# A change to a kernel

A Trainium2 kernel in raw Bass. Each change is traced through the code before it is run; then its result is given, and at the end why.

## The inputs

From the reference program:

~~~python
kernel_name = 'mk_prb_d1_jaxref_r4_4ffff2'
~~~

The reference program's inputs, by name, type and shape:

~~~text
L0_attn_x: float32 [16, 512, 256]
L0_attn_log_lambda: float32 [64]
L0_attn_B_w: float32 [64, 256]
L0_attn_C_w: float32 [256, 64]
L0_attn_D_skip: float32 [256]
L0_attn_ssm_norm_w: float32 [256]
L0_attn_ffn_norm_w: float32 [256]
L0_attn_w1: float32 [688, 256]
L0_attn_w2: float32 [256, 688]
L0_attn_w3: float32 [688, 256]
L0_ffn_gate_w: float32 [32, 256]
L0_ffn_gate_bias: float32 [32]
L0_ffn_w_gate: float32 [32, 128, 256]
L0_ffn_w_up: float32 [32, 128, 256]
L0_ffn_w_down: float32 [32, 256, 128]
L0_ffn_sh_gate: float32 [256, 256]
L0_ffn_sh_up: float32 [256, 256]
L0_ffn_sh_down: float32 [256, 256]
~~~

## The kernel

This version passes the check below. Parts that the changes do not touch are left out, as marked.

~~~python
from contextlib import ExitStack
import concourse.bass as bass
from concourse import mybir
P = 128
F32 = mybir.dt.float32
BF16 = mybir.dt.bfloat16
U32 = mybir.dt.uint32
ALU = mybir.AluOpType
ACT = mybir.ActivationFunctionType
AX_X = mybir.AxisListType.X
ds = bass.ds
D = 256
DC = D // P
N_STATE = 64
D_FF = 688
FT = -(-D_FF // P)
E = 32
NG = 8
EG = E // NG
TOP_GROUPS = 4
K = 8
INNER = 128
SHARED = 256
ROUTE_SCALE = 2.5
LN_EPS = 1e-5
RMS_EPS = 1e-6
WEXP = 3 * D
ROW = D + E
GT = 4
G = GT * P
class Steps:
    def __init__(self, eng, sem):
        self.eng, self.sem, self.n = eng, sem, 0
    def done(self, ins):
        ins.then_inc(self.sem, 1)
        self.n += 1
    def wait(self):
        self.eng.wait_ge(self.sem, self.n)
def build(nc, x, log_lambda, BT, CT, D_skip, ssm_w, ssm_w_col, ffn_w_col, w13T, w2T, gateT, gate_bias, wexp,
          shguT, shdT, out):
    T = x.shape[0]
    NT = T // P
    GROUPS = T // G
    HALVES = 2
    HT = NT // HALVES
    HW = HT * E
    NTILE = HT * K + E
    PAIRS = NTILE // 2
    ALL = HALVES * PAIRS
    NSLOT = NTILE * P
    SPAN = NSLOT + E * P
    TE_C = -(-NTILE // P)
    RING = 4
    CH = FT + SHARED // P
    HALF = CH // 2
    FIRST = 9
    LATE = range(FIRST, GROUPS)
    QUARTER = HT // 4
    assert GROUPS == 16 and NT == 64 and CH == 8 and NTILE % 2 == 0
    sorted_rows = [nc.dram_tensor(f"sorted_rows{h_}", [SPAN, ROW], F32).ap() for h_ in range(HALVES)]
    results = [nc.dram_tensor(f"results{h_}", [NSLOT, D], F32).ap() for h_ in range(HALVES)]
    parts = nc.dram_tensor("parts", [T, D], F32).ap()
    te_dram = nc.dram_tensor("te_dram", [HALVES, 2, P * TE_C], U32).ap()
    with ExitStack() as ctx:
        def sb(name, shape, dt=F32):
            return ctx.enter_context(nc.sbuf_tensor(name, shape, dt))
        def sem(name):
            return ctx.enter_context(nc.semaphore(name))
        def sems(name, n):
            return [sem(f"{name}{j}") for j in range(n)]
        big = sb("big", [P, E * WEXP])
        AT_X = 11264
        AT_ROWS = AT_X + 4 * GT * D
        assert AT_ROWS + HT * ROW == E * WEXP
        xr = [big[:, AT_X + j * GT * D:AT_X + (j + 1) * GT * D].rearrange("p (t d) -> p t d", d=D) for j in range(4)]
        xe = sb("xe", [P, HT * ROW])
        rows_of = [big[:, AT_ROWS:].rearrange("p (t w) -> p t w", w=ROW), xe[:, :].rearrange("p (t w) -> p t w", w=ROW)]
        gathered_at = [xe[:, j * K * D:(j + 1) * K * D].rearrange("p (k d) -> p k d", d=D) for j in range(RING)]
        part_tile = [xe[:, (RING * K + j) * D:(RING * K + j + 1) * D] for j in range(RING)]
        w13 = sb("w13", [P, 2, DC, D_FF])
        w2 = sb("w2", [P, FT, D])
        shgu = sb("shgu", [P, 2, DC, SHARED])
        shd = sb("shd", [P, SHARED // P, D])
        bT = sb("bT", [P, DC, N_STATE])
        cT = sb("cT", [N_STATE, D])
        gT = sb("gT", [P, DC, E])
        skip_w = sb("skip_w", [P, D])
        ssmw_col = sb("ssmw_col", [P, DC])
# ... lines 89 to 94 left out
        before = sb("before", [P, P], BF16)
# ... lines 96 to 98 left out
        rms_eps = sb("rms_eps", [P, 1])
        slots = sb("slots", [P, NT, K], U32)
        te_row = sb("te_row", [1, 2 * HALVES * NTILE], U32)
        te_u = sb("te_u", [P, 2, TE_C], U32)
        bn6 = sb("bn6", [P, 2, GT, 6])
        mv = sb("mv", [P, NT, 2])
        rstd = sb("rstd", [P, NT])
        nmr = sb("nmr", [P, NT])
        rinv = sb("rinv", [P, NT])
        ssz = sb("ssz", [P, GT])
        rz = sb("rz", [P, GT])
        at = [0]
        def scratch(n):
            at[0] += n
            assert at[0] <= AT_X
            return big[:, at[0] - n:at[0]]
        logits = scratch(NT * E)
        scores = scratch(NT * E)
        sc, work, sel, table, wt = (scratch(HW) for _ in range(5))
        masked, slot_t, repl = table, table, work
# ... lines 119 to 136 left out
        def te(a):
            return a.rearrange("p (t e) -> p t e", e=E)
        def scores_of(h):
            return te(scores)[:, h * HT:(h + 1) * HT, :]
        ARENA = 9472
        arena = sb("arena", [P, ARENA])
        at[0] = 0
        def take(n):
            at[0] += n
            assert at[0] <= ARENA
            return arena[:, at[0] - n:at[0]]
# ... lines 148 to 154 left out
        HR = 3
# ... lines 156 to 173 left out
        ps = ctx.enter_context(nc.psum_tensor("ps", [P, 8, 512], F32))
# ... lines 175 to 206 left out
        te_ready = sem("te_ready")
        te_stored = sems("te_stored", HALVES)
        te_loaded = sem("te_loaded")
        xn_ready = sem("xn_ready")
# ... lines 211 to 217 left out
        x1_ready = sem("x1_ready")
        x_used = sem("x_used")
        rms_z_ready = sem("rms_z_ready")
        z_ready = sem("z_ready")
# ... lines 222 to 226 left out
        down_done = sem("down_done")
        part_ready = sem("part_ready")
        part_stored = sems("part_stored", 2)
        scattered = [sems(f"scattered{h_}_", 4) for h_ in range(HALVES)]
        wexp_loaded = sem("wexp_loaded")
        rows_loaded = sems("rows_loaded", RING)
        rposed = sem("rposed")
        rT_ready = sem("rT_ready")
        wgu_ready = sem("wgu_ready")
        egu_ready = sem("egu_ready")
        eg_ready = sem("eg_ready")
        eh_ready = sem("eh_ready")
        ey_ready = sem("ey_ready")
        ey_act = sem("ey_act")
        ey_dve = sem("ey_dve")
        ey_stored = sems("ey_stored", RING)
        gathered = sems("gathered", RING)
        part_loaded = sems("part_loaded", RING)
        summed = sem("summed")
        out_stored = sems("out_stored", RING)
        block = ctx.enter_context(nc.Block())
        CONSTS = 13
        WEXP_LOADS = 1 + 1 + 4
        def f_rows(s):
            return P if s < CH - 1 else D_FF - (FT - 1) * P
        def group_rows(t, g):
            return t[g * G:(g + 1) * G, :].rearrange("(t p) d -> p t d", p=P)
        def xn_of(g):
            if g in LATE:
                return xn_late
            return rows_of[g // 8][:, g % 8 * GT:(g % 8 + 1) * GT, 0:D]
        def x_of(g):
            return xr[g % 4]
        def part_of(g):
            return part_late[g % 3] if g in LATE else part_early[g % 2]
        def pair_rows(of_halves, n):
            at_row = n % PAIRS * 2 * P
            return of_halves[n // PAIRS][at_row:at_row + 2 * P, :].rearrange("(s p) w -> p s w", p=P)
        def combine_after(n):
            return [i for i in range(HT) if PAIRS + 6 + i * 13 // 3 == n]
        def results_stored(eng, pairs):
            for q in range(RING):
                eng.wait_ge(ey_stored[q], 16 * len(range(q, pairs, RING)))
        def scattered_all(eng, half):
            for j in range(4):
                eng.wait_ge(scattered[half][j], 16 * K * QUARTER)
        @block.sync
        def _(sp):
            def load_x(n, g):
                sp.dma_start(xr[n % 4], group_rows(x, g)).then_inc(x_loaded[n % 4], 16)
            def load_x_a0(n):
                if n >= 4:
                    sp.wait_ge(a0_xn_dve, n - 3)
                    sp.wait_ge(a0_xn_act, n - 3)
                load_x(n, n % GROUPS)
            for n in range(8):
                load_x_a0(n)
            for dst, src in ((bT[:, :, :], BT), (ssmw_col[:, :], ssm_w_col),
# ... lines 285 to 293 left out
                sp.dma_start(dst, src).then_inc(consts_loaded, 16)
            for n in range(8, GROUPS + 4):
                load_x_a0(n)
            sp.wait_ge(routing_consts_made, 1)
            for half in range(HALVES):
                sp.dma_start(sorted_rows[half][HT * K * P:NSLOT, :]
                             .rearrange("(t p) w -> p t w", p=P),
                             pad_row.unsqueeze(1).to_broadcast([P, E, ROW])).then_inc(padded[half], 16)
            def store_padding(half, es):
                sp.wait_ge(starts_ready, half + 1)
                sp.wait_ge(padded[half], 16)
                for e in es:
                    start = sp.value_load(pad_starts[half][0:1, e:e + 1], min_val=0, max_val=SPAN - P)
                    sp.dma_start(sorted_rows[half][ds(start, P), :], pad_row).then_inc(padded[half], 16)
            def turn_tile_experts(half):
                sp.wait_ge(te_ready, half + 1)
                sp.dma_start(te_dram[half].rearrange("k (p c) -> p k c", c=TE_C), te_u[:, :, :]
                             ).then_inc(te_stored[half], 16)
                sp.wait_ge(te_stored[half], 16)
                for k in range(2):
                    at_row = (k * HALVES + half) * NTILE
                    sp.dma_start(te_row[:, at_row:at_row + NTILE], te_dram[half, k:k + 1, 0:NTILE]
                                 ).then_inc(te_loaded, 16)
            def load_wexp(lo, hi):
                sp.dma_start(big[:, lo:hi], wexp[:, lo:hi]).then_inc(wexp_loaded, 16)
            def store_part(g):
                sp.wait_ge(part_ready, g + 1)
                sp.dma_start(group_rows(parts, g), part_of(g)).then_inc(part_stored[g % 2], 16)
            store_padding(0, range(E // 2))
            for g in range(FIRST - 1):
                if g + 4 < FIRST:
                    sp.wait_ge(x_used, g + 1)
                    load_x(g + 4, g + 4)
                store_part(g)
                if g == 1:
# ... lines 329 to 333 left out
                if g == 5:
# ... lines 335 to 338 left out
                    load_wexp(0, AT_X)
            sp.wait_ge(x_used, FIRST)
            load_wexp(AT_X, AT_ROWS)
            sp.wait_ge(xposed, FIRST)
            for j in range(4):
                sp.wait_ge(scattered[0][j], 16 * K * QUARTER)
                load_wexp(AT_ROWS + j * QUARTER * ROW, AT_ROWS + (j + 1) * QUARTER * ROW)
            store_part(FIRST - 1)
            def load_rows(n):
                sp.dma_start(rows[n % RING], pair_rows(sorted_rows, n)).then_inc(rows_loaded[n % RING], 16)
            def load_part(i):
                if i >= RING:
                    sp.wait_ge(summed, i - RING + 1)
                sp.dma_start(part_tile[i % RING], parts[i * P:(i + 1) * P, :]).then_inc(part_loaded[i % RING], 16)
            def store_out(i):
                sp.wait_ge(summed, i + 1)
                sp.dma_start(out[i * P:(i + 1) * P, :], gathered_at[i % RING][:, 0, :]).then_inc(out_stored[i % RING], 16)
            sp.wait_ge(zposed, FIRST)
            sp.wait_ge(gu_ready, CH * (FIRST - 1) + 2)
            sp.wait_ge(rms_z_ready, FIRST)
            for n in range(RING):
                load_rows(n)
            for par in range(2):
                sp.wait_ge(part_stored[par], 16 * len(range(par, FIRST, 2)))
            for n in range(ALL):
                sp.wait_ge(ey_act, n + 1)
                sp.wait_ge(ey_dve, n + 1)
                sp.dma_start(pair_rows(results, n), ey[n % RING]).then_inc(ey_stored[n % RING], 16)
                if n + RING == PAIRS:
                    scattered_all(sp, 1)
                if n + RING < ALL:
                    load_rows(n + RING)
                for i in combine_after(n + 6):
                    load_part(i)
                for i in combine_after(n - 2):
                    store_out(i)
            assert not combine_after(ALL - 2) and not combine_after(ALL - 1)
            sp.wait_ge(wgu_ready, ALL)
            for g in range(FIRST, FIRST + 4):
                load_x(g, g)
            for i in range(HT, HT + GT):
                load_part(i)
            for g in LATE:
                for t in range(GT):
                    store_out((g - 1) * GT + t)
                    if t == 2 and g + 4 < GROUPS:
                        sp.wait_ge(x_used, g + 1)
                        load_x(g + 4, g + 4)
            for t in range(GT):
                store_out((GROUPS - 1) * GT + t)
            for q in range(RING):
                sp.wait_ge(out_stored[q], 16 * (NT // RING))
        @block.gpsimd
        def _(pool):
            step = Steps(pool, pool_step)
            step.done(nc.gpsimd.memset(ident[:, :], 0.0))
            step.done(nc.gpsimd.memset(before[:, :], 1.0))
            nc.gpsimd.memset(ones_bf[:, :], 1.0)
            nc.gpsimd.memset(zeros_bf[:, :], 0.0)
            nc.gpsimd.memset(ln_eps[:, :], LN_EPS)
            nc.gpsimd.memset(rms_eps[:, :], RMS_EPS)
            step.wait()
            nc.gpsimd.affine_select(out=ident[:, :], in_=ident[:, :], compare_op=ALU.not_equal, fill=1.0, base=0,
                                    pattern=[[-1, P]], channel_multiplier=1)
            nc.gpsimd.affine_select(out=before[:, :], in_=before[:, :], compare_op=ALU.is_gt, fill=0.0, base=0,
                                    pattern=[[1, P]], channel_multiplier=-1).then_inc(consts_made, 1)
            nc.gpsimd.memset(pad_row, 0.0)
            step.done(nc.gpsimd.memset(restart_et, 1.0))
            nc.gpsimd.iota(tile_u, pattern=[[1, TE_C]], base=0, channel_multiplier=TE_C)
            nc.gpsimd.iota(unused_u, pattern=[[1, E]], base=NTILE, channel_multiplier=0)
            step.wait()
            nc.gpsimd.memset(restart_et.rearrange("p (e t) -> p e t", t=HT)[:, :, 0:1], 0.0
                             ).then_inc(routing_consts_made, 1)
            pool.wait_ge(starts_ready, 1)
            pool.wait_ge(padded[0], 16)
            for e in range(E // 2, E):
                start = pool.value_load(pad_starts[0][0:1, e:e + 1], min_val=0, max_val=SPAN - P)
                pool.dma_start(sorted_rows[0][ds(start, P), :], pad_row).then_inc(padded_by_pool, 16)
            pool.wait_ge(padded_by_pool, 16 * (E // 2))
            pool.wait_ge(padded[0], 16 * (E // 2 + 1))
            for half in range(HALVES):
                if half:
                    pool.wait_ge(padded[1], 16 * (E + 1))
                pool.wait_ge(routing_done, half + 1)
                for t in range(HT):
                    for k in range(K):
                        pool.indirect_dma_start(
                            out=sorted_rows[half],
                            out_offset=bass.IndirectOffsetOnAxis(ap=slots[:, half * HT + t, k:k + 1], axis=0),
                            in_=rows_of[half][:, t, :], in_offset=None).then_inc(scattered[half][t // QUARTER], 16)
            scattered_all(pool, 1)
            for half in range(HALVES):
                results_stored(pool, PAIRS * (half + 1))
                for i in range(half * HT, (half + 1) * HT):
                    if i >= RING:
                        pool.wait_ge(out_stored[i % RING], 16 * (i // RING))
                    for k in range(K):
                        pool.indirect_dma_start(
                            out=gathered_at[i % RING][:, k, :], out_offset=None, in_=results[half],
                            in_offset=bass.IndirectOffsetOnAxis(ap=slots[:, i, k:k + 1], axis=0)
                        ).then_inc(gathered[i % RING], 16)
        @block.scalar
        def _(act):
            step = Steps(act, act_step)
            act.dma_start(gT[:, :, :], gateT).then_inc(router_loaded, 16)
            act.wait_ge(consts_made, 1)
            def a0_std(g):
                act.wait_ge(var_ready, g + 1)
                nc.scalar.activation(rstd[:, g * GT:(g + 1) * GT], mv[:, g * GT:(g + 1) * GT, 1], ACT.Sqrt,
                                     bias=ln_eps[:, :]).then_inc(std_ready, 1)
            def a0_normalise(g):
                act.wait_ge(nmr_ready, g + 1)
                for t in range(GT // 2, GT):
                    i = g * GT + t
                    last = nc.scalar.activation(xn_a0(g)[:, t, :], xr[g % 4][:, t, :],
                                                ACT.Identity, bias=nmr[:, i:i + 1], scale=rstd[:, i:i + 1])
                last.then_inc(a0_xn_act, 1)
            def xn_a0(g):
                return rows_of[g // 8][:, g % 8 * GT:(g % 8 + 1) * GT, 0:D]
            def a0_copy(g):
                act.wait_ge(a0_xposed, g + 1)
                for c in range(DC):
                    last = nc.scalar.activation(a0_xT[g % 2][:, c, :], ps[:, 2 * (g % 2) + c, :], ACT.Copy)
                last.then_inc(a0_xT_ready, 1)
            def a0_copy_products(g):
                act.wait_ge(a0_products_ready, g + 1)
                nc.scalar.activation(a0_lT[g % 2], ps[0:E, 4 + g % 2, :], ACT.Copy).then_inc(a0_lT_ready, 1)
            def a0_keep_logits(g):
                act.wait_ge(a0_logits_ready, g + 1)
                nc.scalar.activation(logits[:, g * GT * E:(g + 1) * GT * E], ps[:, 6 + g % 2, 0:GT * E], ACT.Copy
                                     ).then_inc(logits_kept, 1)
            for g in range(-3, GROUPS):
                if 0 <= g + 2 < GROUPS:
                    a0_normalise(g + 2)
                if 0 <= g + 1 < GROUPS:
                    a0_copy(g + 1)
                if 0 <= g + 3 < GROUPS:
                    a0_std(g + 3)
                if g >= 0:
# ... lines 478 to 483 left out
            def xT_copy(n):
                act.wait_ge(xposed, n + 1)
                for c in range(DC):
                    last = nc.scalar.activation(xT[:, c, :], ps[:, c, :], ACT.Copy)
                last.then_inc(xT_ready, 1)
            def rms_z(n):
                act.wait_ge(x1_ready, n + 1)
                for t in range(GT):
                    last = nc.scalar.activation(z[:, t, :], x1[:, t, :], ACT.Square, accum_out=ssz[:, t:t + 1])
                step.done(last)
                step.wait()
                nc.scalar.activation(ssz[:, :], ssz[:, :], ACT.Sqrt, bias=rms_eps[:, :], scale=1.0 / D
                                     ).then_inc(rms_z_ready, 1)
            def zT_copy(n):
                act.wait_ge(zposed, n + 1)
                for c in range(DC):
                    last = nc.scalar.activation(zT[:, c, :], ps[:, c, :], ACT.Copy)
                last.then_inc(zT_ready, 1)
            def gate_tile(g, s):
                c = CH * g + s
                act.wait_ge(gu_ready, c + 1)
                if c >= 2:
                    act.wait_ge(h_made, c - 1)
                m = f_rows(s)
                nc.scalar.activation(gate[s % 2][0:m, :], ps[0:m, 2 + 2 * (s % 2), :], ACT.Silu
                                     ).then_inc(gate_ready, 1)
            def act_group(g, more):
                for s in range(CH):
                    gate_tile(g, s)
                    if more and s == 1:
                        xT_copy(g + 1)
                    if more and s == 5:
                        rms_z(g + 1)
                if more:
                    zT_copy(g + 1)
            xT_copy(0)
            act.wait_ge(consts_loaded, 16 * CONSTS)
            nc.scalar.activation(lam[:, :], loglam[:, :], ACT.Sigmoid).then_inc(lam_ready, 1)
            act.wait_ge(logits_kept, GROUPS)
            nc.scalar.activation(scores, logits, ACT.Sigmoid).then_inc(scores_ready, 1)
            rms_z(0)
# ... lines 525 to 528 left out
            def load_experts(n):
                act.load(regs[n // 2 % 3], te_row[0:1, HALVES * NTILE + 2 * n:HALVES * NTILE + 2 * n + 4])
            def rT_copy(n):
                act.wait_ge(rposed, n + 1)
                nc.scalar.activation(rT[n % 2], ps[:, n % 2, :], ACT.Copy).then_inc(rT_ready, 1)
            def e_gate(n):
                act.wait_ge(egu_ready, n + 1)
                nc.scalar.activation(
                    eg[n % 2], ps[:, 2 + n % 2, :].rearrange("p (s u i) -> p s u i", s=2, u=2)[:, :, 0, :], ACT.Silu
                ).then_inc(eg_ready, 1)
            def e_out(n):
                e = act.snap(regs[n // 2 % 3][2 * (n % 2)], min_val=0, max_val=E - 1)
                act.wait_ge(ey_ready, n + 1)
                if n >= RING:
                    act.wait_ge(ey_stored[n % RING], 16 * (n // RING))
                nc.scalar.activation(ey[n % RING][:, 0, :], ps[:, 4 + 2 * (n % 2), 0:D], ACT.Copy,
                                     scale=rows[n % RING][:, 0, ds(e + D, 1)]).then_inc(ey_act, 1)
            act.wait_ge(te_loaded, 16 * 2 * HALVES)
            for par in range(2):
                act.wait_ge(part_stored[par], 16 * len(range(par, FIRST, 2)))
            rT_copy(0)
            for n in range(ALL):
# ... lines 551 to 557 left out
            e_out(ALL - 1)
            act.wait_ge(ey_dve, ALL)
            xT_copy(FIRST)
            results_stored(act, ALL)
# ... lines 562 to 566 left out
        def _(dve):
            step = Steps(dve, dve_step)
            tt, tsc = nc.vector.tensor_tensor, nc.vector.tensor_scalar
            def do(ins):
                step.done(ins)
                step.wait()
            def a0_stats(g):
                dve.wait_ge(x_loaded[g % 4], 16 * (g // 4 + 1))
                for t in range(GT):
                    last = nc.vector.bn_stats(bn6[:, g % 2, t, :], xr[g % 4][:, t, :])
                do(last)
                for t in range(GT):
                    last = nc.vector.bn_aggr(mv[:, g * GT + t, :], bn6[:, g % 2, t, :])
                do(last)
                dve.sem_inc(var_ready, 1)
            def normalise(dst, src, g, tiles):
                for t in range(tiles):
                    i = g * GT + t
                    last = tsc(dst[:, t, :], src[:, t, :], rstd[:, i:i + 1], nmr[:, i:i + 1], ALU.mult, ALU.add)
                return last
            def a0_normalise(g):
                of_g = slice(g * GT, (g + 1) * GT)
                dve.wait_ge(std_ready, g + 1)
                do(nc.vector.reciprocal(rstd[:, of_g], rstd[:, of_g]))
                do(nc.vector.scalar_tensor_tensor(nmr[:, of_g], mv[:, of_g, 0], -1.0, rstd[:, of_g],
                                                  ALU.mult, ALU.mult))
                dve.sem_inc(nmr_ready, 1)
                normalise(rows_of[g // 8][:, g % 8 * GT:(g % 8 + 1) * GT, 0:D], xr[g % 4], g, GT // 2
                          ).then_inc(a0_xn_dve, 1)
# ... lines 596 to 600 left out
            def r_pairs(half):
                dve.wait_ge(scores_ready, 1)
                dve.wait_ge(routing_consts_made, 1)
                do(tt(te(sc), scores_of(half), bias_row[:, :].unsqueeze(1).to_broadcast([P, HT, E]), ALU.add))
                v = [sc.rearrange("p (n j) -> p n j", j=EG)[:, :, j] for j in range(EG)]
                tt(hi01, v[0], v[1], ALU.max)
                tt(lo01, v[0], v[1], ALU.min)
                tt(hi23, v[2], v[3], ALU.max)
                do(tt(lo23, v[2], v[3], ALU.min))
            def r_groups():
                tt(gs, hi01, hi23, ALU.max)
                do(tt(lo01, lo01, lo23, ALU.max))
                do(tt(hi01, hi01, hi23, ALU.min))
                do(tt(hi01, hi01, lo01, ALU.max))
                do(tt(gs, gs, hi01, ALU.add))
                for g in range(NG):
                    last = nc.vector.memset(rank_tg[:, :, g:g + 1], float(NG - 1 - g))
                do(last)
            def r_ranks(s):
                do(tt(beats_tg[:, :, 0:NG - s], gs_tg[:, :, 0:NG - s], gs_tg[:, :, s:NG], ALU.is_ge))
                do(tt(rank_tg[:, :, s:NG], rank_tg[:, :, s:NG], beats_tg[:, :, 0:NG - s], ALU.add))
                do(tt(rank_tg[:, :, 0:NG - s], rank_tg[:, :, 0:NG - s], beats_tg[:, :, 0:NG - s], ALU.subtract))
            def r_mask():
                do(tsc(beats, rank, float(TOP_GROUPS), None, ALU.is_lt))
                do(tt(masked.rearrange("p (n j) -> p n j", j=EG), sc.rearrange("p (n j) -> p n j", j=EG),
                      beats.unsqueeze(2).to_broadcast([P, HT * NG, EG]), ALU.mult))
            def r_top8(b):
                for j in range(8):
                    last = nc.vector.max(max8[:, b % 2, j, :], te(masked)[:, 8 * b + j, :])
                do(last)
                for j in range(8):
                    t = 8 * b + j
                    last = nc.vector.match_replace(te(repl)[:, t, :], max8[:, b % 2, j, :], te(masked)[:, t, :], -1e30)
                step.done(last)
            def r_select():
                step.wait()
                tt(sel_et.rearrange("p (e t) -> p t e", t=HT), te(repl), te(masked), ALU.not_equal
                   ).then_inc(sel_et_ready, 1)
                do(tt(sel, repl, masked, ALU.not_equal))
            def r_slots(half, b):
                r = slice(512 * b, 512 * (b + 1))
                counts, ranks = ps[:, 2 + 2 * b, :], ps[:, 3 + 2 * b, :]
                dve.wait_ge(ranks_ready, 2 * half + b + 1)
                do(nc.vector.tensor_tensor_scan(work[:, r], restart_et, counts, 0.0, ALU.mult, ALU.add))
                do(nc.vector.tensor_copy(ne[:, b * 512 // HT:(b + 1) * 512 // HT],
                                         work[:, r].rearrange("p (e t) -> p e t", t=HT)[:, :, HT - 1]))
                do(tt(work[:, r], work[:, r], counts, ALU.subtract))
                step.done(tt(work[:, r], work[:, r], ranks, ALU.add))
                step.wait()
                dve.sem_inc(ranks_used, 1)
            def r_bases(half):
# ... lines 652 to 666 left out
                do(tsc(base, base, float(P), 1.0, ALU.mult, ALU.add))
                tsc(pad_starts[half], full, float(P), None, ALU.mult).then_inc(starts_ready, 1)
            def r_slot_table(half):
                do(tt(te(slot_t).rearrange("p t e -> p e t"), work.rearrange("p (e t) -> p e t", t=HT),
                      base.unsqueeze(2).to_broadcast([P, E, HT]), ALU.add))
                do(tt(slot_t, slot_t, sel, ALU.mult))
                for t in range(HT):
                    last = nc.vector.max(top_slots[:, t * K:(t + 1) * K], te(slot_t)[:, t, :])
                do(last)
                step.done(tsc(slots[:, half * HT:(half + 1) * HT, :].rearrange("p t k -> p (t k)"), top_slots, -1.0,
                              None, ALU.add))
            def r_weights(half):
                do(tt(te(wt), scores_of(half), te(sel), ALU.mult))
                do(nc.vector.tensor_reduce(den, te(wt), AX_X, ALU.add))
                do(tsc(den, den, 1e-20, None, ALU.add))
                do(nc.vector.reciprocal(den, den))
                do(tsc(den, den, ROUTE_SCALE, None, ALU.mult))
                do(tt(rows_of[half][:, :, D:ROW], te(wt), den.unsqueeze(2).to_broadcast([P, HT, E]), ALU.mult))
                dve.sem_inc(routing_done, 1)
            def r_tile_experts(half):
                do(nc.vector.tensor_copy(tile_f, tile_u))
                do(tt(te_cmp, tile_f.unsqueeze(2).to_broadcast([P, TE_C, E]),
                      endt.unsqueeze(1).to_broadcast([P, TE_C, E]), ALU.is_ge))
                do(nc.vector.tensor_reduce(te_f, te_cmp, AX_X, ALU.add))
                do(tsc(te_f, te_f, float(E - 1), None, ALU.min))
                if half:
                    dve.wait_ge(te_stored[half - 1], 16)
                tsc(te_u[:, 0, :], te_f, float(WEXP), None, ALU.mult)
                do(nc.vector.tensor_copy(te_u[:, 1, :], te_f))
                dve.sem_inc(te_ready, 1)
# ... lines 697 to 711 left out
            def route(g, s):
                if g == 0:
                    r_choice(0, s)
                for half, after in ((0, 1), (1, 4)):
                    if g == after and s == 0:
                        r_slot_table(half)
                        r_weights(half)
                    if g == after and s == 1:
                        r_tile_experts(half)
                k = (CH * g + s - 12) // 2
                if 0 <= k < 8 and s % 2 == 0:
                    r_choice(1, k)
            def route_late(g):
                if g in (0, 3):
                    half = g // 3
                    r_slots(half, 0)
                    r_slots(half, 1)
                    r_bases(half)
            def a1_norm(g):
                if g in LATE:
                    dve.wait_ge(x_loaded[g % 4], 16 * ((GROUPS + g) // 4 + 1))
                    normalise(xn_late, x_of(g), g, GT).then_inc(xn_ready, 1)
            def bu_scale(n):
                dve.wait_ge(bu_ready, n + 1)
                tt(bu, ps[:, 0, 0:GT * N_STATE].rearrange("p (t n) -> p t n", n=N_STATE),
                   rinv[:, n * GT:(n + 1) * GT].unsqueeze(2).to_broadcast([P, GT, N_STATE]), ALU.mult
                   ).then_inc(bu_scaled, 1)
            def scan(n):
                dve.wait_ge(buT_ready, n + 1)
                nc.vector.tensor_tensor_scan(hs, lam_b[:, :], ps[0:N_STATE, 1, :], 0.0, ALU.mult, ALU.add
                                             ).then_inc(hs_ready, 1)
            def make_x1(n):
                for t in range(GT):
                    last = nc.vector.scalar_tensor_tensor(z[:, t, :], xn_of(n)[:, t, :],
                                                          rinv[:, n * GT + t:n * GT + t + 1],
                                                          skip_w[:, :], ALU.mult, ALU.mult)
                do(last)
                do(tt(z, z, xn_of(n), ALU.add))
                dve.wait_ge(y_ready, n + 1)
                for b in range(2):
                    last = tt(x1[:, 2 * b:2 * b + 2, :], z[:, 2 * b:2 * b + 2, :],
                              ps[:, b, :].rearrange("p (t d) -> p t d", d=D), ALU.add)
                last.then_inc(x1_ready, 1)
                dve.wait_ge(x1_ready, n + 1)
                dve.wait_ge(x_loaded[n % 4], 16 * ((GROUPS + n) // 4 + 1))
                if 2 <= n < FIRST:
                    dve.wait_ge(part_stored[n % 2], 16 * (n // 2))
                tt(part_of(n), x_of(n), x1, ALU.add).then_inc(x_used, 1)
            def make_z(n):
                dve.wait_ge(rms_z_ready, n + 1)
                do(nc.vector.reciprocal(rz[:, :], ssz[:, :]))
                for t in range(GT):
                    last = tsc(z[:, t, :], x1[:, t, :], rz[:, t:t + 1], None, ALU.mult)
                last.then_inc(z_ready, 1)
            def h_tile(g, s):
                c = CH * g + s
                m = f_rows(s)
                dve.wait_ge(gate_ready, c + 1)
                if c >= HR:
                    dve.wait_ge(down_done, c - HR + 1)
                tt(h[c % HR][0:m, :], gate[s % 2][0:m, :], ps[0:m, 3 + 2 * (s % 2), :], ALU.mult).then_inc(h_made, 1)
            def finish_part(g):
                dve.wait_ge(down_done, CH * (g + 1))
                for b in range(2):
                    last = tt(part_of(g)[:, 2 * b:2 * b + 2, :], part_of(g)[:, 2 * b:2 * b + 2, :],
                              ps[:, 6 + b, :].rearrange("p (t d) -> p t d", d=D), ALU.add)
                step.done(last)
                step.wait()
                dve.sem_inc(part_ready, 1)
            def combine(i):
                y = gathered_at[i % RING]
                dve.wait_ge(gathered[i % RING], 16 * K * (i // RING + 1))
                do(tt(y[:, 0:4, :], y[:, 0:4, :], y[:, 4:8, :], ALU.add))
                do(tt(y[:, 0:2, :], y[:, 0:2, :], y[:, 2:4, :], ALU.add))
                do(tt(y[:, 0, :], y[:, 0, :], y[:, 1, :], ALU.add))
                if i // GT in LATE:
                    rest = part_of(i // GT)[:, i % GT, :]
                else:
                    dve.wait_ge(part_loaded[i % RING], 16 * (i // RING + 1))
                    rest = part_tile[i % RING]
                tt(y[:, 0, :], y[:, 0, :], rest, ALU.add).then_inc(summed, 1)
            def dve_group(g, more):
                if more:
                    a1_norm(g + 1)
                for s in range(CH):
                    h_tile(g, s)
                    if g < FIRST:
                        route(g, s)
                    elif s % 2 == 1:
                        combine((g - 1) * GT + s // 2)
                    if more and s == 2:
                        bu_scale(g + 1)
                    if more and s == 3:
                        scan(g + 1)
                    if more and s == 4:
                        make_x1(g + 1)
                    if more and s == 6:
                        make_z(g + 1)
                finish_part(g)
                if g < FIRST:
                    route_late(g)
            do(tt(rinv[:, :], mv[:, :, 1], rstd[:, :], ALU.mult))
            tt(rinv[:, :], rinv[:, :], rstd[:, :], ALU.mult).then_inc(ms_x_ready, 1)
            dve.wait_ge(consts_loaded, 16 * CONSTS)
            for c in range(DC):
                last = tsc(bT[:, c, :], bT[:, c, :], ssmw_col[:, c:c + 1], None, ALU.mult)
            last.then_inc(bT_folded, 1)
            do(nc.vector.memset(lam_b[:, :], 1.0))
# ... lines 820 to 823 left out
            dve.wait_ge(lam_ready, 1)
            do(tsc(lam_b[:, :], lam_b[:, :], lam[:, :], None, ALU.mult))
            scan(0)
            for c in range(DC):
                for m in range(2):
                    last = tsc(w13[:, m, c, :], w13[:, m, c, :], ffnw_col[:, c:c + 1], None, ALU.mult)
            last.then_inc(w13_folded, 1)
            make_x1(0)
# ... lines 832 to 836 left out
            def load_tables(n):
                dve.load(offsets[n // 2 % 3], te_row[0:1, 2 * n:2 * n + 4])
                dve.load(experts[n // 2 % 3], te_row[0:1, HALVES * NTILE + 2 * n:HALVES * NTILE + 2 * n + 4])
            def copy_weights(n):
                if n >= 2:
                    dve.wait_ge(egu_ready, n - 1)
                for s in range(2):
                    at_w = dve.snap(offsets[n // 2 % 3][2 * (n % 2) + s], min_val=0, max_val=(E - 1) * WEXP)
                    last = nc.vector.tensor_copy(wgu[n % 2][:, s, :], big[:, ds(at_w, 4 * INNER)])
                last.then_inc(wgu_ready, 1)
            def e_hidden(n):
                dve.wait_ge(eg_ready, n + 1)
                if n >= 2:
                    dve.wait_ge(ey_ready, n - 1)
                tt(eh[n % 2], eg[n % 2], ps[:, 2 + n % 2, :].rearrange("p (s u i) -> p s u i", s=2, u=2)[:, :, 1, :],
                   ALU.mult).then_inc(eh_ready, 1)
            def e_out(n):
                e = dve.snap(experts[n // 2 % 3][2 * (n % 2) + 1], min_val=0, max_val=E - 1)
                dve.wait_ge(ey_ready, n + 1)
                if n >= RING:
                    dve.wait_ge(ey_stored[n % RING], 16 * (n // RING))
                tsc(ey[n % RING][:, 1, :], ps[:, 5 + 2 * (n % 2), 0:D], rows[n % RING][:, 1, ds(e + D, 1)], None,
                    ALU.mult).then_inc(ey_dve, 1)
            dve.wait_ge(te_loaded, 16 * 2 * HALVES)
            dve.wait_ge(wexp_loaded, 16 * WEXP_LOADS)
            for par in range(2):
                dve.wait_ge(part_stored[par], 16 * len(range(par, FIRST, 2)))
            load_tables(0)
            copy_weights(0)
            for n in range(ALL):
                if n + 1 < ALL:
                    if n % 2 == 1:
                        load_tables(n + 1)
                    copy_weights(n + 1)
                e_hidden(n)
                if n >= 1:
                    e_out(n - 1)
                for i in combine_after(n):
                    combine(i)
            e_out(ALL - 1)
            dve.wait_ge(ey_act, ALL)
            a1_norm(FIRST)
            bu_scale(FIRST)
            scan(FIRST)
            make_x1(FIRST)
            make_z(FIRST)
            results_stored(dve, ALL)
            for g in LATE:
                dve_group(g, g + 1 < GROUPS)
            for t in range(GT):
                combine((GROUPS - 1) * GT + t)
        @block.tensor
        def _(pe):
            mm, tp = nc.tensor.matmul, nc.tensor.transpose
            def a0_transpose(g):
                pe.wait_ge(a0_xn_dve, g + 1)
                pe.wait_ge(a0_xn_act, g + 1)
                src = rows_of[g // 8][:, g % 8 * GT:(g % 8 + 1) * GT, 0:D]
                for c in range(DC):
                    for t in range(GT):
                        last = tp(ps[:, 2 * (g % 2) + c, t * P:(t + 1) * P], src[:, t, c * P:(c + 1) * P], ident[:, :])
                last.then_inc(a0_xposed, 1)
            def a0_router(g):
                pe.wait_ge(a0_xT_ready, g + 1)
                for c in range(DC):
                    last = mm(ps[0:E, 4 + g % 2, :], gT[:, c, :], a0_xT[g % 2][:, c, :], start=c == 0, stop=c == DC - 1)
                last.then_inc(a0_products_ready, 1)
            def a0_logits(g):
                pe.wait_ge(a0_lT_ready, g + 1)
                if g >= 2:
                    pe.wait_ge(logits_kept, g - 1)
                for t in range(GT):
                    last = tp(ps[:, 6 + g % 2, t * E:(t + 1) * E], a0_lT[g % 2][:, t * P:(t + 1) * P], ident[0:E, 0:E])
                last.then_inc(a0_logits_ready, 1)
            pe.wait_ge(consts_made, 1)
            pe.wait_ge(router_loaded, 16)
            a0_transpose(0)
            for g in range(GROUPS):
                if g + 1 < GROUPS:
                    a0_transpose(g + 1)
                a0_router(g)
                if g >= 1:
                    a0_logits(g - 1)
            a0_logits(GROUPS - 1)
            def rank_product(half, b):
                cols = sel_et[:, 512 * b:512 * (b + 1)]
                mm(ps[:, 2 + 2 * b, :], ones_bf[:, :], cols, start=True, stop=True)
                mm(ps[:, 3 + 2 * b, :], before[:, :], cols, start=True, stop=True).then_inc(ranks_ready, 1)
            def transpose_group(src, posed):
                for c in range(DC):
                    for t in range(GT):
                        last = tp(ps[:, c, t * P:(t + 1) * P], src[:, t, c * P:(c + 1) * P], ident[:, :])
                last.then_inc(posed, 1)
            def transpose_x(n):
                if n in LATE:
                    pe.wait_ge(xn_ready, n - FIRST + 1)
                transpose_group(xn_of(n), xposed)
            def transpose_z(n):
                pe.wait_ge(z_ready, n + 1)
                transpose_group(z, zposed)
            def bu_product(n):
                pe.wait_ge(xT_ready, n + 1)
                for t in range(GT):
                    for c in range(DC):
                        last = mm(ps[:, 0, t * N_STATE:(t + 1) * N_STATE], xT[:, c, t * P:(t + 1) * P],
                                  bT[:, c, :], start=c == 0, stop=c == DC - 1)
                last.then_inc(bu_ready, 1)
            def bu_transpose(n):
                pe.wait_ge(bu_scaled, n + 1)
                for t in range(GT):
                    last = tp(ps[0:N_STATE, 1, t * P:(t + 1) * P], bu[:, t, :], ident[:, :])
                last.then_inc(buT_ready, 1)
            def y_product(n):
                pe.wait_ge(hs_ready, n + 1)
                for t in range(GT):
                    last = mm(ps[:, t // 2, (t % 2) * D:(t % 2 + 1) * D], hs[:, t * P:(t + 1) * P], cT[:, :],
                              start=True, stop=True)
                last.then_inc(y_ready, 1)
# ... lines 955 to 967 left out
            def down_product(g, s):
                c = CH * g + s
                pe.wait_ge(h_made, c + 1)
                if s == 0:
                    if g > 0:
                        pe.wait_ge(part_ready, g)
                    for b in range(2):
                        mm(ps[:, 6 + b, :], zeros_bf[:, :],
# ... lines 976 to 982 left out
            def pe_group(g, more):
# ... lines 984 to 1003 left out
                if g in (0, 3):
# ... lines 1005 to 1007 left out
                    rank_product(g // 3, 1)
            pe.wait_ge(a0_xT_ready, GROUPS)
            transpose_x(0)
            pe.wait_ge(bT_folded, 1)
# ... lines 1012 to 1016 left out
            transpose_z(0)
            pe.wait_ge(logits_kept, GROUPS)
            for g in range(FIRST):
                pe_group(g, g + 1 < FIRST)
            regs = [[pe.alloc_register(f"offset{j}_{k}") for k in range(4)] for j in range(3)]
            def load_offsets(n):
                pe.load(regs[n // 2 % 3], te_row[0:1, 2 * n:2 * n + 4])
            def r_transpose(n):
                pe.wait_ge(rows_loaded[n % RING], 16 * (n // RING + 1))
                for s in range(2):
                    for c in range(DC):
                        j = 2 * s + c
                        last = tp(ps[:, n % 2, j * P:(j + 1) * P], rows[n % RING][:, s, c * P:(c + 1) * P], ident[:, :])
                last.then_inc(rposed, 1)
# ... lines 1031 to 1042 left out
            def e_down(n):
                if n >= 2:
                    pe.wait_ge(ey_act, n - 1)
                    pe.wait_ge(ey_dve, n - 1)
                pe.wait_ge(eh_ready, n + 1)
                for s in range(2):
                    at_w = pe.snap(regs[n // 2 % 3][2 * (n % 2) + s], min_val=0, max_val=(E - 1) * WEXP)
                    last = mm(ps[:, 4 + 2 * (n % 2) + s, 0:D], eh[n % 2][:, s, :], big[:, ds(at_w + 2 * D, D)],
                              start=True, stop=True)
                last.then_inc(ey_ready, 1)
            pe.wait_ge(te_loaded, 16 * 2 * HALVES)
            pe.wait_ge(zT_ready, FIRST)
            pe.wait_ge(part_ready, FIRST)
            r_transpose(0)
            pe.wait_ge(wexp_loaded, 16 * WEXP_LOADS)
# ... lines 1058 to 1070 left out
            transpose_z(FIRST)
            pe.wait_ge(ey_act, ALL)
            pe.wait_ge(ey_dve, ALL)
            for g in LATE:
                pe_group(g, g + 1 < GROUPS)
def kernel(**inputs):
# ... lines 1077 to 1080 left out
    def split(m):
        return m.reshape(-1, P, m.shape[1]).transpose(1, 0, 2)
# ... lines 1083 to 1104 left out
    args = [nc.dram_tensor(k, v.shape, mybir.dt.from_np(v.dtype), kind="ExternalInput").ap()
            for k, v in arrays.items()]
    out = nc.dram_tensor("out", arrays["in_x"].shape, F32, kind="ExternalOutput").ap()
# ... lines 1108 to 1111 left out
~~~

## The check

Each version is built for the chip and then run in the instruction-level simulator with its race detector on. The run must end, and the outputs must be finite and agree with the reference within bounds. A version can fail by a data race, a semaphore race, a deadlock, NaN or inf, wrong values, a read of memory that it has not written, or a refusal by the build. The simulator fills memory that was never written with NaN and refuses most reads of bytes that still belong to an earlier tile. The race detector takes semaphore waits and drains, with what follows from them, as order. Queue order serves between TensorE's matmuls and transposes, except in the row-tile case below; on another engine it does not order a compute instruction's write after an earlier compute instruction's read, whatever the distance. It also counts as data races, when nothing orders them, two engines on one PSUM bank and 32-partition quadrant, reads included; two matmuls from different row tiles of one tiling mode into one bank and quadrant; and two Pool instructions in which different Q7 cores both read or both write the same 16 partitions, the cores being counted from each operand's start partition. A wait on an engine's compute instruction covers its earlier compute instructions. Most reads of SBUF or PSUM bytes last written under another tensor's name are refused, padding included.

## Change 1, to the kernel above

~~~diff
--- before.py
+++ after.py
@@ -75,8 +75,7 @@
         xr = [big[:, AT_X + j * GT * D:AT_X + (j + 1) * GT * D].rearrange("p (t d) -> p t d", d=D) for j in range(4)]
         xe = sb("xe", [P, HT * ROW])
         rows_of = [big[:, AT_ROWS:].rearrange("p (t w) -> p t w", w=ROW), xe[:, :].rearrange("p (t w) -> p t w", w=ROW)]
-        gathered_at = [xe[:, j * K * D:(j + 1) * K * D].rearrange("p (k d) -> p k d", d=D) for j in range(RING)]
-        part_tile = [xe[:, (RING * K + j) * D:(RING * K + j + 1) * D] for j in range(RING)]
+        acc = [xe[:, j * GT * D:(j + 1) * GT * D].rearrange("p (t d) -> p t d", d=D) for j in range(RING)]
         w13 = sb("w13", [P, 2, DC, D_FF])
         w2 = sb("w2", [P, FT, D])
         shgu = sb("shgu", [P, 2, DC, SHARED])
@@ -240,9 +239,9 @@
         ey_act = sem("ey_act")
         ey_dve = sem("ey_dve")
         ey_stored = sems("ey_stored", RING)
-        gathered = sems("gathered", RING)
+        gathered = [sems(f"gathered{j}_", GT) for j in range(RING)]
         part_loaded = sems("part_loaded", RING)
-        summed = sem("summed")
+        sums_stored = sems("sums_stored", RING)
         out_stored = sems("out_stored", RING)
         block = ctx.enter_context(nc.Block())
         CONSTS = 13
@@ -262,8 +261,9 @@
         def pair_rows(of_halves, n):
             at_row = n % PAIRS * 2 * P
             return of_halves[n // PAIRS][at_row:at_row + 2 * P, :].rearrange("(s p) w -> p s w", p=P)
-        def combine_after(n):
-            return [i for i in range(HT) if PAIRS + 6 + i * 13 // 3 == n]
+        def sums_gathered(eng, g, k):
+            for t in range(GT):
+                eng.wait_ge(gathered[g % RING][t], 16 * (K * (g // RING) + k))
         def results_stored(eng, pairs):
             for q in range(RING):
                 eng.wait_ge(ey_stored[q], 16 * len(range(q, pairs, RING)))
@@ -346,13 +346,12 @@
             store_part(FIRST - 1)
             def load_rows(n):
                 sp.dma_start(rows[n % RING], pair_rows(sorted_rows, n)).then_inc(rows_loaded[n % RING], 16)
-            def load_part(i):
-                if i >= RING:
-                    sp.wait_ge(summed, i - RING + 1)
-                sp.dma_start(part_tile[i % RING], parts[i * P:(i + 1) * P, :]).then_inc(part_loaded[i % RING], 16)
-            def store_out(i):
-                sp.wait_ge(summed, i + 1)
-                sp.dma_start(out[i * P:(i + 1) * P, :], gathered_at[i % RING][:, 0, :]).then_inc(out_stored[i % RING], 16)
+            def store_out(g):
+                if g < FIRST:
+                    sums_gathered(sp, g, K)
+                else:
+                    sp.wait_ge(part_ready, g + 1)
+                sp.dma_start(group_rows(out, g), acc[g % RING]).then_inc(out_stored[g % RING], 16)
             sp.wait_ge(zposed, FIRST)
             sp.wait_ge(gu_ready, CH * (FIRST - 1) + 2)
             sp.wait_ge(rms_z_ready, FIRST)
@@ -368,26 +367,18 @@
                     scattered_all(sp, 1)
                 if n + RING < ALL:
                     load_rows(n + RING)
-                for i in combine_after(n + 6):
-                    load_part(i)
-                for i in combine_after(n - 2):
-                    store_out(i)
-            assert not combine_after(ALL - 2) and not combine_after(ALL - 1)
             sp.wait_ge(wgu_ready, ALL)
             for g in range(FIRST, FIRST + 4):
                 load_x(g, g)
-            for i in range(HT, HT + GT):
-                load_part(i)
             for g in LATE:
-                for t in range(GT):
-                    store_out((g - 1) * GT + t)
-                    if t == 2 and g + 4 < GROUPS:
-                        sp.wait_ge(x_used, g + 1)
-                        load_x(g + 4, g + 4)
-            for t in range(GT):
-                store_out((GROUPS - 1) * GT + t)
-            for q in range(RING):
-                sp.wait_ge(out_stored[q], 16 * (NT // RING))
+                if g + 4 < GROUPS:
+                    sp.wait_ge(x_used, g + 1)
+                    load_x(g + 4, g + 4)
+                store_out(g - 1)
+            store_out(GROUPS - 1)
+            for j in range(RING):
+                sp.wait_ge(sums_stored[j], 16 * len(range(j, FIRST - 1, RING)))
+                sp.wait_ge(out_stored[j], 16 * len([g for g in range(FIRST - 1, GROUPS) if g % RING == j]))
         @block.gpsimd
         def _(pool):
             step = Steps(pool, pool_step)
@@ -427,16 +418,47 @@
                             out_offset=bass.IndirectOffsetOnAxis(ap=slots[:, half * HT + t, k:k + 1], axis=0),
                             in_=rows_of[half][:, t, :], in_offset=None).then_inc(scattered[half][t // QUARTER], 16)
             scattered_all(pool, 1)
-            for half in range(HALVES):
-                results_stored(pool, PAIRS * (half + 1))
-                for i in range(half * HT, (half + 1) * HT):
-                    if i >= RING:
-                        pool.wait_ge(out_stored[i % RING], 16 * (i // RING))
-                    for k in range(K):
+            def sums_free(g):
+                if g - RING < FIRST - 1:
+                    pool.wait_ge(sums_stored[g % RING], 16 * (g // RING))
+                else:
+                    pool.wait_ge(out_stored[g % RING], 16 * ((g - FIRST + 1) // RING))
+            def load_part(g):
+                if g >= RING:
+                    sums_free(g)
+                pool.dma_start(acc[g % RING], group_rows(parts, g)).then_inc(part_loaded[g % RING], 16)
+            def gather_sums(g):
+                if g < FIRST:
+                    pool.wait_ge(part_loaded[g % RING], 16 * (g // RING + 1))
+                else:
+                    sums_free(g)
+                for k in range(K):
+                    for t in range(GT):
+                        if k:
+                            pool.wait_ge(gathered[g % RING][t], 16 * (K * (g // RING) + k))
                         pool.indirect_dma_start(
-                            out=gathered_at[i % RING][:, k, :], out_offset=None, in_=results[half],
-                            in_offset=bass.IndirectOffsetOnAxis(ap=slots[:, i, k:k + 1], axis=0)
-                        ).then_inc(gathered[i % RING], 16)
+                            out=acc[g % RING][:, t, :], out_offset=None, in_=results[g // (GROUPS // HALVES)],
+                            in_offset=bass.IndirectOffsetOnAxis(ap=slots[:, g * GT + t, k:k + 1], axis=0),
+                            compute_op=ALU.add if k or g < FIRST else ALU.bypass
+                        ).then_inc(gathered[g % RING][t], 16)
+            def store_sums(g):
+                sums_gathered(pool, g, K)
+                pool.dma_start(group_rows(out, g), acc[g % RING]).then_inc(sums_stored[g % RING], 16)
+            for par in range(2):
+                pool.wait_ge(part_stored[par], 16 * len(range(par, FIRST, 2)))
+            for g in range(RING):
+                load_part(g)
+            results_stored(pool, PAIRS)
+            for g in range(FIRST - 1):
+                gather_sums(g)
+                if g >= 1:
+                    store_sums(g - 1)
+                if g >= 2 and g + 2 < FIRST:
+                    load_part(g + 2)
+            store_sums(FIRST - 2)
+            results_stored(pool, ALL)
+            for g in range(FIRST - 1, GROUPS):
+                gather_sums(g)
         @block.scalar
         def _(act):
             step = Steps(act, act_step)
@@ -771,25 +793,17 @@
                     dve.wait_ge(down_done, c - HR + 1)
                 tt(h[c % HR][0:m, :], gate[s % 2][0:m, :], ps[0:m, 3 + 2 * (s % 2), :], ALU.mult).then_inc(h_made, 1)
             def finish_part(g):
+                whole = acc[g % RING] if g in LATE else part_of(g)
                 dve.wait_ge(down_done, CH * (g + 1))
                 for b in range(2):
-                    last = tt(part_of(g)[:, 2 * b:2 * b + 2, :], part_of(g)[:, 2 * b:2 * b + 2, :],
+                    last = tt(whole[:, 2 * b:2 * b + 2, :], whole[:, 2 * b:2 * b + 2, :],
                               ps[:, 6 + b, :].rearrange("p (t d) -> p t d", d=D), ALU.add)
                 step.done(last)
                 step.wait()
                 dve.sem_inc(part_ready, 1)
-            def combine(i):
-                y = gathered_at[i % RING]
-                dve.wait_ge(gathered[i % RING], 16 * K * (i // RING + 1))
-                do(tt(y[:, 0:4, :], y[:, 0:4, :], y[:, 4:8, :], ALU.add))
-                do(tt(y[:, 0:2, :], y[:, 0:2, :], y[:, 2:4, :], ALU.add))
-                do(tt(y[:, 0, :], y[:, 0, :], y[:, 1, :], ALU.add))
-                if i // GT in LATE:
-                    rest = part_of(i // GT)[:, i % GT, :]
-                else:
-                    dve.wait_ge(part_loaded[i % RING], 16 * (i // RING + 1))
-                    rest = part_tile[i % RING]
-                tt(y[:, 0, :], y[:, 0, :], rest, ALU.add).then_inc(summed, 1)
+            def add_sums(g):
+                sums_gathered(dve, g, K)
+                do(tt(acc[g % RING], acc[g % RING], part_of(g), ALU.add))
             def dve_group(g, more):
                 if more:
                     a1_norm(g + 1)
@@ -797,8 +811,6 @@
                     h_tile(g, s)
                     if g < FIRST:
                         route(g, s)
-                    elif s % 2 == 1:
-                        combine((g - 1) * GT + s // 2)
                     if more and s == 2:
                         bu_scale(g + 1)
                     if more and s == 3:
@@ -807,6 +819,8 @@
                         make_x1(g + 1)
                     if more and s == 6:
                         make_z(g + 1)
+                if g in LATE:
+                    add_sums(g)
                 finish_part(g)
                 if g < FIRST:
                     route_late(g)
@@ -871,8 +885,6 @@
                 e_hidden(n)
                 if n >= 1:
                     e_out(n - 1)
-                for i in combine_after(n):
-                    combine(i)
             e_out(ALL - 1)
             dve.wait_ge(ey_act, ALL)
             a1_norm(FIRST)
@@ -880,11 +892,8 @@
             scan(FIRST)
             make_x1(FIRST)
             make_z(FIRST)
-            results_stored(dve, ALL)
             for g in LATE:
                 dve_group(g, g + 1 < GROUPS)
-            for t in range(GT):
-                combine((GROUPS - 1) * GT + t)
         @block.tensor
         def _(pe):
             mm, tp = nc.tensor.matmul, nc.tensor.transpose
~~~

### Trace

1. The hunks, in order.
   - `gathered_at` and `part_tile` (views of `xe`) become `acc`: four views of `GT*D` = 1024 columns.
   - `gathered` becomes 4×4 semaphores, `summed` goes, and `sums_stored` (4) arrives.
   - `combine_after` is replaced by `sums_gathered`.
   - On SP, per-tile `load_part`/`store_out` become per-group `store_out`, and the `load_x` order and final waits change.
   - On Pool, `load_part`, accumulating `gather_sums` and `store_sums` are added.
   - On DVE, `combine` goes, `add_sums` comes, `finish_part` of late groups works in `acc`, and `results_stored(dve, ALL)` is removed.

2. Bounds and earlier users of `xe`. `acc` ends at column 4096; `xe` has 32·288 = 9216. Could `load_part(0..3)` overwrite rows still in use? The half-1 scatters read them, and Pool first runs `scattered_all(pool, 1)`, with 16·8·8 = 1024 on each of four semaphores, the exact total. Group 8 also uses `rows_of[1]` tiles 0..3: PE's transpose and DVE's `make_x1(8)` read them. Pool waits `part_stored[0]` ≥ 80 (groups 0,2,4,6,8) and `part_stored[1]` ≥ 64. Group 8's store follows `part_ready` 9, hence `finish_part(8)`, hence both readers. The tensor name stays `xe`, so no read crosses names. The same waits order the DRAM read of `parts` after SP's stores.

3. `load_part` trips. Groups 0..3 go at once. At g=2 comes `load_part(4)`: `sums_free(4)` waits `sums_stored[0]` ≥ 16, and `store_sums(0)` was issued at g=1. At g=6 comes `load_part(8)`: `sums_stored[0]` ≥ 32, from stores 0 and 4, the latter issued at g=5. All these waits have their producers already issued on the same queue, so Pool cannot block itself.

4. Accumulation order. The Trainium skill's DMA page says an accumulating DMA reads its destination and writes later with nothing holding the bytes, so the earlier DMA's semaphore must be waited for. For g=0: k=0 follows `part_loaded[0]` ≥ 16; k=1, tile t, follows `gathered[0][t]` ≥ 16; k=7 follows ≥ 112. For g=8: `part_loaded[0]` ≥ 48 (groups 0, 4, 8), then k=1 waits 16·(16+1) = 272, with 256 left from groups 0 and 4. Each (slot, tile) semaphore has only one DMA in flight, because the k-th is awaited before the next. Different tiles use disjoint columns. The engine is Pool, where accumulation is allowed; data is fp32 throughout, and no destination element repeats in one DMA.

5. Late groups begin with `ALU.bypass`, so nothing stale is summed. Is the slot free? g=9: 9−4 < 8, `sums_stored[1]` ≥ 32, from stores 1 and 5. g=11: `sums_stored[3]` ≥ 32, from 3 and 7. g=12: `out_stored[0]` ≥ 16·((12−8)//4) = 16, the SP store of group 8. g=15: (15−8)//4 = 1, `out_stored[3]` ≥ 16, the store of group 11. Each releases the right buffer. Sources use `results[g // 8]`: half 0 for 0..7 after `results_stored(pool, PAIRS)`, half 1 from g=8 after `results_stored(pool, ALL)`.

6. Consumers. Pool's `store_sums(g-1)` waits all four tiles at K. `store_sums(7)` after the loop completes 0..7. SP's `store_out(8)` waits 16·24 = 384 per tile. DVE's `add_sums(9)` waits 384 on `gathered[1][t]`: groups 1, 5, 9 contribute 8 each. The next increment to such a semaphore comes from g+4, which waits for g's output store, so a wait cannot be met by a foreign increment.

7. DVE arithmetic. `add_sums(g)` reads `part_of(g)`, written by `make_x1(g)`. Is that write ordered on DVE? The later `do(...)` of `make_z(g)` is a completion wait covering it. `add_sums` ends in `do`, so `finish_part` may read `acc`; it waits `down_done`, adds banks 6 and 7, and only after `step.wait()` raises `part_ready`. Value for late g: eight expert results + x + x1 + FFN. For g<9 the stored part already holds x + x1 + FFN. Nothing is counted twice. `part_late[g % 3]` is rewritten three groups later, after the `do`.

8. Removed `results_stored(dve, ALL)`. Could DVE now overwrite `ey` while its store reads it? The old code ran `a1_norm`, `scan`, `make_x1` and `make_z` for group 9 before that wait, so `xn_late`, `bu`, `hs`, `z`, `x1` and `part_late[0]` were already written there without it. Still new before any gate is `a1_norm(10)`, which writes the same `xn_late`. Then `h_tile(9, 0)` waits `gate_ready` 73, which ACT raises for late groups; ACT's `results_stored(act, ALL)` is printed before the left-out lines that follow, where the late ACT groups must be issued. So `h`, `part_late[1]` and `part_late[2]` are ordered through ACT. The removed `combine` waits guarded only the removed buffers.

9. Deadlock around SP. After `wgu_ready`, x 9..12 load. g=9: `x_used` ≥ 10 from `make_x1(9)`, load 13, `store_out(8)`. g=10: `x_used` ≥ 11 is raised at s=4 of `dve_group(9)`, before `add_sums(9)` blocks, load 14, `store_out(9)` after `part_ready` 10. g=11: load 15. DVE needs x 13 only in `dve_group(12)`. Pool's g=13 needs the store of 9, which needs the gathers of 9 and DVE. PE waits `part_ready`, which DVE reaches once the gathers finish. No cycle appears.

10. End and legality. SP waits `sums_stored[j]` ≥ 32 and `out_stored[j]` ≥ 32 (8 and 12, 9 and 13, …), so all 16 groups have landed. `acc` is [P, 4, 256], equal to `group_rows`. Semaphores grow by 15; the total lies partly in left-out lines. The Trainium skill describes accumulating indirect DMA only in its scatter rule by name; it puts no bar on a gather that accumulates into SBUF.

11. The left-out parts of `pe_group`, `down_product` and the arena layout are not guessed at. The riskiest new access is the repeated accumulate into `acc`; it is closed by `pool.wait_ge(gathered[g % RING][t], 16 * (K * (g // RING) + k))`, and its first trip by `part_loaded` or `sums_free`. The removed DVE wait is closed through `gate_ready`. No fault stands, so a pass is forecast, with residual doubt over the build's view of the accumulating gather.

Verdict before the run: it passes the check (chance of passing: 83 in 100).

### Result

The version passed the check.

## Why change 1 passed

A near version failed with a data race:

~~~text
RaceCondition: Single-core race (core 0)
READ(xe) without proper synchronization with prior op WRITE(xe) that updates part_loaded0 to 64, but this READ only waited on part_loaded0 >= 48. Both are SDMA packets (numbered per (queue, engine) ring, over the whole run, in the order their producers registered them): prior is packets on SWDGE queue 0 (qPoolDynamic) engines 0,1,2,3,4,5,6,7,8,9,10,11,12,13,14,15 (#801 on engine 0); current is packets on SWDGE queue 0 (qPoolDynamic) engines 0,1,2,3,4,5,6,7,8,9,10,11,12,13,14,15 (#802 on engine 0): same ring (engine 0), but no packet from #801 up to (not including) #802 carries DMB, and a bit o [cut]
[cut]
~~~

From that version to this one (the hunks that bear on the fault; 5 others are left out):

~~~diff
--- before.py
+++ after.py
@@ -450,5 +457,4 @@
                     load_part(g + 2)
             store_sums(FIRST - 2)
-            load_part(FIRST - 1)
             results_stored(pool, ALL)
             for g in range(FIRST - 1, GROUPS):
~~~

Each accumulating gather reads `acc` and writes it later, so a plain load still in flight on the same slot must be awaited in full. The easiest place to break is slot 0 at group 8. Its gather waits `part_loaded[g % RING], 16 * (g // RING + 1)`, which is 48. That count is right only if groups 0, 4 and 8 each load once. In this version the line `if g >= 2 and g + 2 < FIRST:` issues `load_part(8)` at g=6, and nothing loads group 8 again.

The near version kept that line and also had `load_part(FIRST - 1)` after `store_sums(FIRST - 2)`. That was a second load of group 8, the fourth increment of `part_loaded0`, bringing it to 64. The message says exactly this: a write that "updates part_loaded0 to 64", a read that "only waited on part_loaded0 >= 48", on adjacent packets of one Pool ring. The read is likely the first gather of group 8.

The rule is in the message, and the DMA page agrees: one queue does not order a DMA's read or write after an earlier DMA's write, so the full semaphore must be awaited. Later accumulates are chained by `16 * (K * (g // RING) + k)`. The split into `sums_stored` and `out_stored` also separates Pool's stores from SP's; no version with one shared semaphore is shown.

On a chip. No chip run of this version is shown, and a pass in the simulator leaves that open.

The trace in hindsight. The forecast was right. Step 4 decided it: `part_loaded[0]` ≥ 48 from groups 0, 4, 8, with 272 against 256 for the next accumulate. Steps 3 and 5 supply the single load of group 8 and the slot release.

Step 10 is false in "describes accumulating indirect DMA only in its scatter rule by name": the DMA page also has a rule for "Any accumulating DMA (direct or indirect)".

Step 8 rests partly on left-out ACT lines and the unseen arena layout, step 10 on an unseen semaphore total and on the builder taking an accumulating gather; the pass settles these for the checker only.

To carry over. When a ring of DMA buffers is refilled by code in several places, count how often each group is loaded and compare that with the semaphore value its accumulating reader awaits; the queue does not order a later read or write after the write of one extra load.
